# A change to a kernel

A Trainium2 kernel in raw Bass. Each change is traced through the code before it is run; then its result is given, and at the end why.

## The kernel

This version passes the check below. Lines that stand in the diff are not repeated here, as marked.

~~~python
from contextlib import ExitStack
import concourse.bass as bass
from concourse import mybir
F32 = mybir.dt.float32
I32 = mybir.dt.int32
U32 = mybir.dt.uint32
ALU = mybir.AluOpType
ACT = mybir.ActivationFunctionType
P = 128
NF = 26
K = 32
# ... lines 12 to 69 stand in the diff
        def psum(name):
            return ctx.enter_context(nc.psum_tensor(name, [P, 512], F32))
        def sem(name):
            return ctx.enter_context(nc.semaphore(name))
        ids_sb = sb("ids_sb", [P, NT, NF], I32)
        ids_now = [sb(f"ids_now{i}", [P, NF], I32) for i in range(2)]
# ... lines 76 to 89 stand in the diff
        wt1d_sb = sb("wt1d_sb", [DD, H1])
        wt2_sb = sb("wt2_sb", [P, C1, H2])
        wt3_sb = sb("wt3_sb", [P, C2])
        bt1_sb = sb("bt1_sb", [P, C1])
        bt2_sb = sb("bt2_sb", [P, C2])
        b2_sb = sb("b2_sb", [P, 1])
        b2k = sb("b2k", [P, 1])
        dense_sb = sb("dense_sb", [P, NT, DD])
        dense_t = sb("dense_t", [DD, BATCH])
        z_sb = sb("z_sb", [P, 2, P])
        h1_sb = sb("h1_sb", [P, C1, P])
        h2_sb = sb("h2_sb", [P, C2, P])
        y_sb = sb("y_sb", [1, BATCH])
        ring = [psum(f"ring{i}") for i in range(RING)]
        z_ps = psum("z_ps")
        h1_ps = psum("h1_ps")
        h2_ps = psum("h2_ps")
        ids_in = sem("ids_in")
        w1_in = sem("w1_in")
        w2_in = sem("w2_in")
        dense_in = sem("dense_in")
        mlp_in = sem("mlp_in")
        zeroed = sem("zeroed")
# ... lines 113 to 132 stand in the diff
            base = tensor[:]
            return bass.AP(tensor=base.tensor, offset=base.offset + offset,
# ... lines 135 to 140 stand in the diff
            sp.dma_start(ids_sb[:], ids.rearrange("(t p) f -> p t f", p=P)).then_inc(ids_in, 16)
            sp.dma_start(w2_sb, w2).then_inc(w2_in, 16)
            sp.dma_start(w1_sb[:], w1.rearrange("i p q -> i (p q)")).then_inc(w1_in, 16)
            with nc.allow_non_contiguous_dma(reason="one value per partition"):
                sp.dma_start(w1s[:, ONE:ONE + 1], b1.rearrange("(i o) -> i o", o=1)).then_inc(w1_in, 16)
            sp.dma_start(dense_sb[:], dense.rearrange("(t p) d -> p t d", p=P)).then_inc(dense_in, 16)
            sp.dma_start(wt1_sb[:], wt1[0:2 * P, :].rearrange("(c p) n -> p c n", p=P)).then_inc(mlp_in, 16)
            sp.dma_start(wt1d_sb[:], wt1[2 * P:2 * P + DD, :]).then_inc(mlp_in, 16)
            sp.dma_start(wt2_sb[:], wt2.rearrange("(c p) n -> p c n", p=P)).then_inc(mlp_in, 16)
            with nc.allow_non_contiguous_dma(reason="one value per partition"):
                sp.dma_start(wt3_sb[:], wt3.rearrange("(c p) o -> p (c o)", p=P)).then_inc(mlp_in, 16)
# ... lines 152 to 157 stand in the diff
        @block.gpsimd
        def _(pool):
            nc.gpsimd.memset(ident[:], 0.0)
            nc.gpsimd.memset(bd[0][:], 0.0).then_inc(zeroed, 1)
            pool.wait_ge(zeroed, 1)
            nc.gpsimd.affine_select(out=ident[:], in_=ident[:], compare_op=ALU.not_equal, fill=1.0,
                                    base=0, pattern=[[-1, P]], channel_multiplier=1).then_inc(ident_ready, 1)
            pool.wait_ge(ids_in, 16)
            with pool.Fori(0, NT // 2) as i:
                for par in range(2):
                    pool.wait_ge(emb_used[par], i + 1)
                    nc.gpsimd.tensor_copy(ids_now[par][:], ids_sb[:, bass.ds(i * 2 + par, 1), :]
# ... lines 170 to 176 stand in the diff
                                in_offset=bass.IndirectOffsetOnAxis(
                                    ap=ids_now[par][:, f:f + 1].bitcast(U32), axis=0),
                            ).then_inc(gathered[par][x], 16)
        @block.vector
        def _(dve):
            nc.vector.memset(bd[1][:], 0.0).then_inc(cleared_vec, 1)
            nc.vector.memset(pairs[:, :, ONE:ONE + 1], 1.0)
            dve.wait_ge(cleared_vec, 1)
# ... lines 185 to 209 stand in the diff
                nc.vector.tensor_copy(w2t[:, 4 * n:4 * n + m, :].rearrange("i j h -> i (j h)"),
                                      ring_of(n)[:, 0:m * P]).then_inc(emptied_v, 1)
            def transpose_set(x, t, par):
# ... lines 213 to 303 stand in the diff
                return nc.scalar.activation(dst, src, ACT.Copy)
            def fill_block_diagonal(x, t, par):
# ... lines 306 to 323 stand in the diff
                    last = nc.scalar.activation(h1_sb[:, c, :], h1_ps[:, P * c:P * c + P], ACT.Relu,
                                                bias=bt1_sb[:, c:c + 1])
                last.then_inc(h1_ready, 1)
            def empty_h2(t):
                act.wait_ge(h2_done, t + 1)
                for c in range(C2):
                    last = nc.scalar.activation(h2_sb[:, c, :], h2_ps[:, P * c:P * c + P], ACT.Relu,
                                                bias=bt2_sb[:, c:c + 1])
                last.then_inc(h2_ready, 1)
            def empty_y(t):
                act.wait_ge(y_done, t + 1)
                copy(y_sb[:, bass.ds(t * P, P)], h2_ps[0:1, C2 * P:C2 * P + P]).then_inc(y_ready, 1)
            def empty_z(t):
                act.wait_ge(z_done, t + 1)
# ... lines 338 to 359 stand in the diff
                copy(w2t[:, 4 * n:4 * n + m, :].rearrange("i j h -> i (j h)"),
                     ring_of(n)[:, 0:m * P]).then_inc(emptied_s, 1)
            for n in range(DN_FILLS):
                act.wait_ge(fills, DN_FILL0 + n + 1)
                copy(dense_t[:, 4 * P * n:4 * P * n + 4 * P], ring_of(DN_FILL0 + n)[0:DD, :]
# ... lines 365 to 390 stand in the diff
            empty_y(NT - 1)
        @block.tensor
        def _(pe):
            def early_slot(n):
                if n >= RING:
                    if n - RING in BY_VECTOR:
# ... lines 397 to 425 stand in the diff
                for c in range(C1):
                    cols = slice(P * c, P * c + P)
                    pe.matmul(h1_ps[:, cols], wt1_sb[:, 0, cols], z_sb[:, 0, :], start=True, stop=False)
                    pe.matmul(h1_ps[:, cols], wt1_sb[:, 1, cols], z_sb[:, 1, :], start=False, stop=False)
                    mm = pe.matmul(h1_ps[:, cols], wt1d_sb[:, cols], dense_t[:, bass.ds(t * P, P)],
                                   start=False, stop=True)
                mm.then_inc(h1_done, 1)
            def layer2(t):
                pe.wait_ge(h1_ready, t + 1)
                for c in range(C2):
                    for k in range(C1):
                        mm = pe.matmul(h2_ps[:, P * c:P * c + P], wt2_sb[:, k, P * c:P * c + P],
                                       h1_sb[:, k, :], start=(k == 0), stop=(k == C1 - 1))
                mm.then_inc(h2_done, 1)
            def layer3(t):
                pe.wait_ge(h2_ready, t + 1)
                for k in range(C2):
# ... lines 443 to 457 stand in the diff
            pe.wait_ge(w2_in, 16)
            for n in range(W2_FILLS):
                early_slot(n)
                for u in range(min(4, NF - 4 * n)):
                    mm = pe.transpose(ring_of(n)[:, P * u:P * u + P], w2_sb[:, :, 4 * n + u], ident[:])
                mm.then_inc(fills, 1)
            pe.wait_ge(dense_in, 16)
            for n in range(DN_FILLS):
                early_slot(DN_FILL0 + n)
                for u in range(4):
                    mm = pe.transpose(ring_of(DN_FILL0 + n)[0:DD, P * u:P * u + P],
                                      dense_sb[:, 4 * n + u, :], ident[:])
                mm.then_inc(fills, 1)
            pe.wait_ge(w1_folded, 1)
            pe.wait_ge(emptied_v, emptied_by_vector(W2_FILLS - 1))
# ... lines 473 to 497 stand in the diff
            layer3(NT - 1)
def kernel(**inputs):
    import numpy as np
    import concourse.bacc as bacc
    from concourse.bass_utils import run_bass_kernel_spmd
    nc = bacc.Bacc("TRN2", target_bir_lowering=False, num_devices=1)
    arrays = {}
    def dram(name):
        a = np.ascontiguousarray(inputs[name])
        arrays[f"in_{name}"] = a
        return nc.dram_tensor(f"in_{name}", a.shape, mybir.dt.from_np(a.dtype), kind="ExternalInput").ap()
    tables = [dram(f"tbl_{f}") for f in range(26)]
    dense, ids = dram("dense_ctx"), dram("ids")
    mlp = [dram(n) for n in ("W_top1", "b_top1", "W_top2", "b_top2", "W_top3")]
    cin = [dram(n) for n in ("L0_rec_W1", "L0_rec_b1", "L0_rec_W2", "L0_rec_b2")]
    out = nc.dram_tensor("out_y", (dense.shape[0], 1), F32, kind="ExternalOutput").ap()
    dlrm_kernel(nc, dense, ids, tables, *mlp, *cin, out)
    r = run_bass_kernel_spmd(nc, [arrays], core_ids=[0])
    return r.results[0]["out_y"]
~~~

## The check

Each version is built for the chip and then run in the instruction-level simulator with its race detector on. The run must end, and the outputs must be finite and agree with the reference within bounds. A version can fail by a data race, a semaphore race, a deadlock, NaN or inf, wrong values, a read of memory that it has not written, or a refusal by the build. The simulator fills memory that was never written with NaN and refuses most reads of bytes that still belong to an earlier tile.

## Change 1, to the kernel above

~~~diff
--- before.py
+++ after.py
@@ -12,58 +12,63 @@
 NJ = NF + 1
 NG = P // K
 NS = P // NG
-SETS = (15, 6, 5)
-FIRST = (0, 15, 21)
-NA, NB, NC = SETS
-NX = NB + NC
-AA0 = 0
-ONE = 120
-BB0 = 121
-AX0 = 142
-BC0 = AX0 + NX * NA
-CC0 = BC0 + NC * NB
-NP = CC0 + 3 * NC
-AC0 = AX0 + NB * NA
-ROW0 = (0, BB0, AC0)
-ROWS = (BB0, AC0 - BB0, NP - AC0)
-assert NP == 352 and max(ROWS) <= P
-WRAP = (7, 2, 2)
-XE0 = (0, 22, 30)
-XE = 37
-VT0 = (0, 27, 39)
-NVT = 45
-JS = tuple(NJ - f for f in FIRST)
-T0 = (0, JS[0] * P, (JS[0] + JS[1]) * P)
-TLEN = sum(JS) * P
-PER = (4, 8, 16)
-FILLS = tuple(NS // n for n in PER)
-FILL0 = (0, 8, 12)
-NFILL = sum(FILLS)
+SETS = (14, 12)
+FIRST = (0, 14)
+NA, NW = SETS
+def shifts(n):
+    runs = [(0, 0, 0, n)]
+    for d in range(1, (n + 1) // 2):
+        runs += [(d, 0, d, n - d), (d, n - d, 0, d)]
+    if n % 2 == 0:
+        runs.append((n // 2, 0, n // 2, n // 2))
+    return runs
+ONE = 0
+ONE_A = 1
+AA = ONE_A + NA
+WW = AA + NA * (NA + 1) // 2
+ROWS = (WW, NW * (NW + 1) // 2)
+ROW0 = (0, WW)
+NP = sum(ROWS)
+AW = NP
+NV = NP + NW * NA
+assert max(ROWS) <= P and NV <= 512
+WRAP = (NA // 2 - 1, NW // 2 - 1)
+XE0 = (0, NA + WRAP[0])
+XE = XE0[1] + NW + WRAP[1]
+CROSS_W = NW // 2
+CROSS = CROSS_W * NA
+VT0 = (0, NJ)
+VT_CROSS = 2 * NJ
+NVT = VT_CROSS + 2
+PER = 4
+FILLS = NS // PER
+NFILL = 2 * FILLS
 RING = 4
 W2_FILL0, W2_FILLS = 0, 7
 DN_FILL0, DN_FILLS = 7, 2
-V_FILL0, V_FILLS = 9, NF
-VT_FILL0 = V_FILL0 + V_FILLS
-VT_BLOCKS = [(x, j, min(4, JS[x] - j)) for x in range(3) for j in range(0, JS[x], 4)]
-PRE = VT_FILL0 + len(VT_BLOCKS)
-BY_VECTOR = [n for n in range(PRE) if (n < DN_FILL0 and n % 2) or (n >= VT_FILL0 and n % 2)]
+V_FILL0 = 9
+PRE = V_FILL0 + NF
+VT_FILL0 = PRE + NFILL
+VT_BLOCKS = [(x, s, min(4, NJ - s)) for x in range(2) for s in range(0, NJ, 4)] + [(2, 0, 2)]
+TILE1 = VT_FILL0 + len(VT_BLOCKS)
+VT_ROWS = ROWS + (CROSS,)
+BY_VECTOR = [n for n in range(TILE1) if (n < DN_FILL0 and n % 2) or (n >= VT_FILL0 and n % 2)]
 def emptied_by_vector(n):
     return len([f for f in BY_VECTOR if f <= n])
 def emptied_by_scalar(n):
     return n + 1 - emptied_by_vector(n)
-def shifts(n, full):
-    runs = [(0, 0, 0, n)]
-    for d in range(1, full):
-        runs += [(d, 0, d, n - d), (d, n - d, 0, d)]
-    if n % 2 == 0:
-        runs.append((full, 0, full, n // 2))
-    return runs
+def fills_before(t):
+    return PRE if isinstance(t, int) and t == 0 else t * NFILL + (TILE1 - NFILL)
+def emptied_s_at(t, m):
+    if isinstance(t, int) and t == 0:
+        return emptied_by_scalar(PRE + m)
+    return t * NFILL + (TILE1 - NFILL + m + 1 - len(BY_VECTOR))
 def dlrm_kernel(nc, dense, ids, tables, wt1, bt1, wt2, bt2, wt3, w1, b1, w2, b2, out):
     BATCH, DD = dense.shape
     NT = BATCH // P
     H1, H2 = wt1.shape[1], wt2.shape[1]
     C1, C2 = H1 // P, H2 // P
-    assert NT % 2 == 0 and NT >= 4
+    assert NT % 2 == 0 and NT >= 4 and NFILL % RING == 0
     with ExitStack() as ctx:
         def sb(name, shape, dt=F32):
             return ctx.enter_context(nc.sbuf_tensor(name, shape, dt))
@@ -76,14 +81,14 @@
         emb = [sb(f"emb{i}", [P, NF * K]) for i in range(2)]
         xe = sb("xe", [P, XE * NS])
         pairs = sb("pairs", [P, NS, NP])
-        bd = [sb(f"bd{i}", [P, NS, NG, NJ]) for i in range(2)]
-        shared = sb("shared", [P, NF * NP])
-        v = shared
-        prod = shared
-        w2_sb = shared[:, NF * NP - P * NF:NF * NP].rearrange("h (i j) -> h i j", j=NF)
+        bd = [sb(f"bd{i}", [P, NS, NJ, NG]) for i in range(2)]
+        prod = sb("prod", [P, 2, NJ, P])
+        cross_sb = sb("cross_sb", [CROSS, 2, P])
+        v = sb("v", [P, NF * NV])
+        w2_sb = v[:, NF * NV - P * NF:NF * NV].rearrange("h (i j) -> h i j", j=NF)
         w2t = sb("w2t", [P, NF, P])
         w1_sb = sb("w1_sb", [P, NF * NF])
-        w1s = sb("w1s", [P, NP])
+        w1s = sb("w1s", [P, NV])
         vt = sb("vt", [P, NVT, P])
         ident = sb("ident", [P, P])
         wt1_sb = sb("wt1_sb", [P, 2, H1])
@@ -113,20 +118,21 @@
         ident_ready = sem("ident_ready")
         cleared_vec = sem("cleared_vec")
         ids_copied = sem("ids_copied")
-        gathered = [[sem(f"gathered{i}{x}") for x in "abc"] for i in range(2)]
+        gathered = [[sem(f"gathered{i}{x}") for x in "aw"] for i in range(2)]
         emb_used = [sem(f"emb_used{i}") for i in range(2)]
         w1_folded = sem("w1_folded")
         v_folding = sem("v_folding")
         fills = sem("fills")
         emptied_s = sem("emptied_s")
         emptied_v = sem("emptied_v")
-        xe_ready = [sem(f"xe_ready{x}") for x in "abc"]
-        pairs_ready = [sem(f"pairs_ready{x}") for x in "abc"]
+        xe_ready = [sem(f"xe_ready{x}") for x in "aw"]
+        pairs_ready = [sem(f"pairs_ready{x}") for x in "aw"]
         bd_ready = sem("bd_ready")
         b2_scaled = sem("b2_scaled")
         z_done, z_ready = sem("z_done"), sem("z_ready")
         h1_done, h1_ready = sem("h1_done"), sem("h1_ready")
         h2_done, h2_ready = sem("h2_done"), sem("h2_ready")
+        cross_in = sem("cross_in")
         y_done, y_ready = sem("y_done"), sem("y_ready")
         out_done = sem("out_done")
         def view(tensor, offset, dims, part=P):
@@ -135,6 +141,8 @@
                            ap=[[base.ap[0][0], part]] + [[s, c] for s, c in dims])
         def ring_of(n):
             return ring[n % RING]
+        def tile_bank(t, m):
+            return ring_of((PRE if isinstance(t, int) and t == 0 else TILE1) + m)
         block = ctx.enter_context(nc.Block())
         @block.sync
         def _(sp):
@@ -152,6 +160,15 @@
                 sp.dma_start(bt1_sb[:], bt1.rearrange("(c p) -> p c", p=P)).then_inc(mlp_in, 16)
                 sp.dma_start(bt2_sb[:], bt2.rearrange("(c p) -> p c", p=P)).then_inc(mlp_in, 16)
                 sp.dma_start(b2_sb[:], b2.rearrange("(h o) -> h o", o=1)).then_inc(mlp_in, 16)
+            def move_cross(t):
+                sp.wait_ge(emptied_s, emptied_s_at(t, FILLS - 1))
+                for w in range(NW):
+                    r = w % CROSS_W * NA
+                    sp.dma_start(cross_sb[r:r + NA, w // CROSS_W, :],
+                                 prod[ONE_A:ONE_A + NA, 0, 1 + NA + w, :]).then_inc(cross_in, 16)
+            move_cross(0)
+            with sp.Fori(1, NT) as t:
+                move_cross(t)
             sp.wait_ge(y_ready, NT)
             sp.dma_start(out.rearrange("b o -> o b"), y_sb[:]).then_inc(out_done, 16)
             sp.wait_ge(out_done, 16)
@@ -170,7 +187,7 @@
                                           ).then_inc(ids_copied, 1)
                     pool.wait_ge(ids_copied, i * 2 + par + 1)
                     pool.nop(nofuse=True)
-                    for x in range(3):
+                    for x in range(2):
                         for f in range(FIRST[x], FIRST[x] + SETS[x]):
                             pool.indirect_dma_start(
                                 out=emb[par][:, K * f:K * f + K], out_offset=None, in_=tables[f][:, :],
@@ -185,25 +202,23 @@
             dve.wait_ge(zeroed, 1)
             for par in range(2):
                 for g in range(NG - 1):
-                    nc.vector.memset(bd[par][K * g:K * g + K, :, g, NF], 1.0)
-                nc.vector.memset(bd[par][K * (NG - 1):P, :, NG - 1, NF], 1.0).then_inc(emb_used[par], 1)
+                    nc.vector.memset(bd[par][K * g:K * g + K, :, 0, g], 1.0)
+                nc.vector.memset(bd[par][K * (NG - 1):P, :, 0, NG - 1], 1.0).then_inc(emb_used[par], 1)
+            nc.vector.memset(w1s[:, ONE_A:AA], 0.0)
             dve.wait_ge(w1_in, 32)
-            for n, f0, full, c0 in ((NA, 0, 8, AA0), (NB, FIRST[1], 3, BB0), (NC, FIRST[2], 3, CC0)):
-                for d, p, q, m in shifts(n, full):
-                    dst = view(w1s, c0 + d * n + p, [(1, m)])
-                    pq = view(w1_sb, (f0 + p) * NF + f0 + q, [(NF + 1, m)])
-                    qp = view(w1_sb, (f0 + q) * NF + f0 + p, [(NF + 1, m)])
+            for x, c0 in ((0, AA), (1, WW)):
+                for d, p, q, m in shifts(SETS[x]):
+                    dst = view(w1s, c0 + d * SETS[x] + p, [(1, m)])
+                    pq = view(w1_sb, (FIRST[x] + p) * NF + FIRST[x] + q, [(NF + 1, m)])
+                    qp = view(w1_sb, (FIRST[x] + q) * NF + FIRST[x] + p, [(NF + 1, m)])
                     if d == 0:
                         nc.vector.tensor_copy(dst, pq)
                     else:
                         nc.vector.tensor_tensor(dst, pq, qp, ALU.add)
-            nc.vector.tensor_tensor(view(w1s, AX0, [(NA, NX), (1, NA)]),
-                                    view(w1_sb, FIRST[1], [(1, NX), (NF, NA)]),
-                                    view(w1_sb, FIRST[1] * NF, [(NF, NX), (1, NA)]), ALU.add)
-            nc.vector.tensor_tensor(view(w1s, BC0, [(NB, NC), (1, NB)]),
-                                    view(w1_sb, FIRST[1] * NF + FIRST[2], [(1, NC), (NF, NB)]),
-                                    view(w1_sb, FIRST[2] * NF + FIRST[1], [(NF, NC), (1, NB)]),
-                                    ALU.add).then_inc(w1_folded, 1)
+            nc.vector.tensor_tensor(view(w1s, AW, [(NA, NW), (1, NA)]),
+                                    view(w1_sb, NA, [(1, NW), (NF, NA)]),
+                                    view(w1_sb, NA * NF, [(NF, NW), (1, NA)]), ALU.add
+                                    ).then_inc(w1_folded, 1)
             for n in range(1, W2_FILLS, 2):
                 dve.wait_ge(fills, n + 1)
                 m = min(4, NF - 4 * n)
@@ -213,91 +228,65 @@
                 dve.wait_ge(gathered[par][x], (t + (2 - par)) * (8 * SETS[x]))
                 if x == 0:
                     dve.wait_ge(bd_ready, t)
-                    dve.wait_ge(pairs_ready[2], t)
+                    dve.wait_ge(pairs_ready[1], t)
                 src = emb[par][:, K * FIRST[x]:K * (FIRST[x] + SETS[x])]
                 nc.vector.transpose(xe[:, XE0[x] * NS:(XE0[x] + SETS[x]) * NS], src)
                 w0 = XE0[x] + SETS[x]
                 last = nc.vector.transpose(xe[:, w0 * NS:(w0 + WRAP[x]) * NS], src[:, 0:K * WRAP[x]])
                 last.then_inc(xe_ready[x], 1)
                 dve.wait_ge(xe_ready[x], t + 1)
-            def cross(col, n_out, f_out, n_in, f_in):
-                return nc.vector.tensor_tensor(
-                    view(pairs, col, [(NP, NS), (n_in, n_out), (1, n_in)]),
-                    view(xe, f_out * NS, [(1, NS), (NS, n_out), (0, n_in)]),
-                    view(xe, f_in * NS, [(1, NS), (0, n_out), (NS, n_in)]), ALU.mult)
             def within(col, n, f, d0, nd, m):
                 return nc.vector.tensor_tensor(
-                    view(pairs, col, [(NP, NS), (n, nd), (1, m)]),
+                    view(pairs, col + d0 * n, [(NP, NS), (n, nd), (1, m)]),
                     view(xe, f * NS, [(1, NS), (0, nd), (NS, m)]),
                     view(xe, (f + d0) * NS, [(1, NS), (NS, nd), (NS, m)]), ALU.mult)
-            def free_pairs(x, t):
-                if isinstance(t, int) and t == 0:
-                    return
-                dve.wait_ge(fills, t * NFILL + (PRE - NFILL + FILL0[x] + FILLS[x]))
-            def pairs_a(t, par):
-                transpose_set(0, t, par)
-                free_pairs(0, t)
-                within(AA0, NA, XE0[0], 0, 8, NA).then_inc(pairs_ready[0], 1)
-            def pairs_bc(t, par):
-                transpose_set(1, t, par)
-                free_pairs(1, t)
-                within(BB0, NB, XE0[1], 0, 3, NB)
-                within(BB0 + 3 * NB, NB, XE0[1], 3, 1, 3)
-                cross(AX0, NB, XE0[1], NA, XE0[0]).then_inc(pairs_ready[1], 1)
-                transpose_set(2, t, par)
-                free_pairs(2, t)
-                cross(AC0, NC, XE0[2], NA, XE0[0]).then_inc(emb_used[par], 1)
-                cross(BC0, NC, XE0[2], NB, XE0[1])
-                within(CC0, NC, XE0[2], 0, 3, NC).then_inc(pairs_ready[2], 1)
+            def form_pairs(x, t, par):
+                transpose_set(x, t, par)
+                if not (isinstance(t, int) and t == 0):
+                    dve.wait_ge(fills, fills_before(t) - NFILL + (x + 1) * FILLS)
+                if x == 0:
+                    nc.vector.tensor_copy(view(pairs, ONE_A, [(NP, NS), (1, NA)]),
+                                          view(xe, XE0[0] * NS, [(1, NS), (NS, NA)]))
+                n, col = SETS[x], (AA, WW)[x]
+                mm = within(col, n, XE0[x], n // 2, 1, n // 2)
+                if x == 1:
+                    mm.then_inc(emb_used[par], 1)
+                within(col, n, XE0[x], 0, n // 2, n).then_inc(pairs_ready[x], 1)
             def fold(dst_j, dst_col, dst_dims, src_j, src_col, src_dims):
-                dst = view(v, dst_j * NP + dst_col, dst_dims)
-                return nc.vector.tensor_tensor(dst, dst, view(v, src_j * NP + src_col, src_dims), ALU.add)
+                dst = view(v, dst_j * NV + dst_col, dst_dims)
+                return nc.vector.tensor_tensor(dst, dst, view(v, src_j * NV + src_col, src_dims), ALU.add)
             def fold_v():
-                B0, C0 = FIRST[1], FIRST[2]
-                dve.wait_ge(emptied_s, emptied_by_scalar(V_FILL0 + V_FILLS - 1))
+                dve.wait_ge(emptied_s, emptied_by_scalar(V_FILL0 + NF - 1))
                 for half in range(2):
                     if half:
                         dve.wait_ge(v_folding, 1)
-                    for d, p, q, m in shifts(NA, 8):
+                    for d, p, q, m in shifts(NA):
                         if half and d == 0:
                             continue
                         j, a = ((p, q), (q, p))[half]
-                        last = fold(B0, d * NA + p, [(NP, NX), (1, m)], j, AX0 + a, [(NA, NX), (NP + 1, m)])
-                    for d, p, q, m in shifts(NB, 3):
+                        fold(NA, AA + d * NA + p, [(NV, NW), (1, m)], j, AW + a, [(NA, NW), (NV + 1, m)])
+                    for d, p, q, m in shifts(NW):
                         if half and d == 0:
                             continue
-                        j, b = ((p, q), (q, p))[half]
-                        last = fold(C0, BB0 + d * NB + p, [(NP, NC), (1, m)],
-                                    B0 + j, BC0 + b, [(NB, NC), (NP + 1, m)])
-                    dst = [(NP, NC), (NA, NB), (1, NA)]
-                    if half:
-                        last = fold(C0, AX0, dst, 0, BC0, [(NB, NC), (1, NB), (NP, NA)])
-                    else:
-                        last = fold(C0, AX0, dst, B0, AC0, [(NA, NC), (NP, NB), (1, NA)])
-                        for d, p, q, m in shifts(NB, 3):
-                            last = fold(B0 + q, AX0 + p * NA, [(NP + NA, m), (1, NA)],
-                                        0, BB0 + d * NB + p, [(1, m), (NP, NA)])
-                        for d, p, q, m in shifts(NC, 3):
-                            last = fold(C0 + q, AC0 + p * NA, [(NP + NA, m), (1, NA)],
-                                        0, CC0 + d * NC + p, [(1, m), (NP, NA)])
-                            last = fold(C0 + q, BC0 + p * NB, [(NP + NB, m), (1, NB)],
-                                        B0, CC0 + d * NC + p, [(1, m), (NP, NB)])
+                        j, w = ((p, q), (q, p))[half]
+                        last = fold(0, WW + d * NW + p, [(NV, NA), (1, m)],
+                                    NA + j, AW + w * NA, [(1, NA), (NV + NA, m)])
                     last.then_inc(v_folding, 1)
-            pairs_a(0, 0)
+            form_pairs(0, 0, 0)
+            form_pairs(1, 0, 0)
             fold_v()
             for n in [f for f in BY_VECTOR if f >= VT_FILL0]:
-                x, j, m = VT_BLOCKS[n - VT_FILL0]
+                x, b, m = VT_BLOCKS[n - VT_FILL0]
+                b += (0, NJ, VT_CROSS)[x]
                 dve.wait_ge(fills, n + 1)
-                nc.vector.tensor_copy(
-                    vt[0:ROWS[x], VT0[x] + j:VT0[x] + j + m, :].rearrange("r j h -> r (j h)"),
-                    ring_of(n)[0:ROWS[x], 0:m * P]).then_inc(emptied_v, 1)
-            pairs_bc(0, 0)
-            with dve.Fori(0, NT // 2 - 1) as i:
+                nc.vector.tensor_copy(vt[0:VT_ROWS[x], b:b + m, :].rearrange("r j h -> r (j h)"),
+                                      ring_of(n)[0:VT_ROWS[x], 0:m * P]).then_inc(emptied_v, 1)
+            with dve.Fori(1, NT - 1, 2) as t:
                 for u in range(2):
-                    pairs_a(i * 2 + 1 + u, 1 - u)
-                    pairs_bc(i * 2 + 1 + u, 1 - u)
-            pairs_a(NT - 1, 1)
-            pairs_bc(NT - 1, 1)
+                    form_pairs(0, t + u, 1 - u)
+                    form_pairs(1, t + u, 1 - u)
+            form_pairs(0, NT - 1, 1)
+            form_pairs(1, NT - 1, 1)
         @block.scalar
         def _(act):
             def copy(dst, src):
@@ -306,18 +295,17 @@
                 act.wait_ge(xe_ready[x], t + 1)
                 for g in range(NG):
                     rows = slice(K * g, K * g + K)
-                    last = copy(bd[par][rows, :, g, FIRST[x]:FIRST[x] + SETS[x]],
+                    last = copy(bd[par][rows, :, 1 + FIRST[x]:1 + FIRST[x] + SETS[x], g],
                                 xe[rows, XE0[x] * NS:(XE0[x] + SETS[x]) * NS].rearrange(
                                     "p (f s) -> p s f", s=NS))
-                if x == 2:
+                if x == 1:
                     last.then_inc(bd_ready, 1)
             def empty_products(x, t, par):
-                for m in range(FILLS[x]):
-                    act.wait_ge(fills, t * NFILL + (PRE + FILL0[x] + m + 1))
-                    src = ring_of(PRE + par * NFILL + FILL0[x] + m)[0:ROWS[x], 0:PER[x] * NG * JS[x]]
-                    dst = prod[0:ROWS[x], T0[x]:T0[x] + JS[x] * P].rearrange(
-                        "r (j g s) -> r s g j", g=NG, s=NS)[:, m * PER[x]:(m + 1) * PER[x]]
-                    copy(dst, src.rearrange("r (u g j) -> r u g j", g=NG, j=JS[x])).then_inc(emptied_s, 1)
+                for m in range(x * FILLS, (x + 1) * FILLS):
+                    act.wait_ge(fills, fills_before(t) + (m + 1))
+                    src = tile_bank(t, m)[0:ROWS[x], 0:PER * NJ * NG]
+                    dst = view(prod, x * NJ * P + m % FILLS * PER, [(1, PER), (P, NJ), (NS, NG)], ROWS[x])
+                    copy(dst, src.rearrange("r (u j g) -> r u j g", g=NG, j=NJ)).then_inc(emptied_s, 1)
             def empty_h1(t):
                 act.wait_ge(h1_done, t + 1)
                 for c in range(C1):
@@ -338,22 +326,30 @@
                 copy(z_sb[:, 0, :], z_ps[:, P:2 * P])
                 nc.scalar.activation(z_sb[:, 1, :], z_ps[:, 0:P], ACT.Identity,
                                      bias=b2k[:, 0:1]).then_inc(z_ready, 1)
+            def empty_vt():
+                for n in range(VT_FILL0, TILE1):
+                    if n in BY_VECTOR:
+                        continue
+                    x, b, m = VT_BLOCKS[n - VT_FILL0]
+                    b += (0, NJ, VT_CROSS)[x]
+                    act.wait_ge(fills, n + 1)
+                    copy(vt[0:VT_ROWS[x], b:b + m, :].rearrange("r j h -> r (j h)"),
+                         ring_of(n)[0:VT_ROWS[x], 0:m * P]).then_inc(emptied_s, 1)
             def tile(t, par, first=False, last=False):
                 empty_products(0, t, par)
                 if not first:
                     empty_h1(t - 1)
+                    empty_h2(t - 1)
                 empty_products(1, t, par)
-                if not first:
-                    empty_h2(t - 1)
-                empty_products(2, t, par)
-                if not first:
+                if first:
+                    empty_vt()
+                else:
                     empty_y(t - 1)
                 if not last:
                     fill_block_diagonal(0, t + 1, 1 - par)
-                    fill_block_diagonal(1, t + 1, 1 - par)
                 empty_z(t)
                 if not last:
-                    fill_block_diagonal(2, t + 1, 1 - par)
+                    fill_block_diagonal(1, t + 1, 1 - par)
             for n in range(0, W2_FILLS, 2):
                 act.wait_ge(fills, n + 1)
                 m = min(4, NF - 4 * n)
@@ -365,26 +361,18 @@
                      ).then_inc(emptied_s, 1)
             for j in range(NF):
                 act.wait_ge(fills, V_FILL0 + j + 1)
-                copy(v[:, j * NP:j * NP + NP], ring_of(V_FILL0 + j)[:, 0:NP]).then_inc(emptied_s, 1)
+                copy(v[:, j * NV:j * NV + NV], ring_of(V_FILL0 + j)[:, 0:NV]).then_inc(emptied_s, 1)
             act.wait_ge(mlp_in, 7 * 16)
             nc.scalar.mul(b2k[:], b2_sb[:], float(K)).then_inc(b2_scaled, 1)
             act.wait_ge(emb_used[0], 1)
             act.wait_ge(emb_used[1], 1)
             fill_block_diagonal(0, 0, 0)
-            for n in range(VT_FILL0, PRE):
-                if n in BY_VECTOR:
-                    continue
-                x, j, m = VT_BLOCKS[n - VT_FILL0]
-                act.wait_ge(fills, n + 1)
-                copy(vt[0:ROWS[x], VT0[x] + j:VT0[x] + j + m, :].rearrange("r j h -> r (j h)"),
-                     ring_of(n)[0:ROWS[x], 0:m * P]).then_inc(emptied_s, 1)
             fill_block_diagonal(1, 0, 0)
-            fill_block_diagonal(2, 0, 0)
             act.wait_ge(b2_scaled, 1)
             tile(0, 0, first=True)
-            with act.Fori(0, NT // 2 - 1) as i:
+            with act.Fori(1, NT - 1, 2) as t:
                 for u in range(2):
-                    tile(i * 2 + 1 + u, 1 - u)
+                    tile(t + u, 1 - u)
             tile(NT - 1, 1, last=True)
             empty_h1(NT - 1)
             empty_h2(NT - 1)
@@ -397,29 +385,31 @@
                         pe.wait_ge(emptied_v, emptied_by_vector(n - RING))
                     else:
                         pe.wait_ge(emptied_s, emptied_by_scalar(n - RING))
-            def products(x, t, par, first):
+            def products(x, t, par):
                 pe.wait_ge(pairs_ready[x], t + 1)
                 if x == 0:
                     pe.wait_ge(bd_ready, t + 1)
-                n = NG * JS[x]
-                for m in range(FILLS[x]):
-                    if not first or FILL0[x] + m >= RING:
-                        pe.wait_ge(emptied_s, t * NFILL + (emptied_by_scalar(PRE - 1) + FILL0[x] + m - RING + 1))
-                    for u in range(PER[x]):
-                        s = m * PER[x] + u
-                        mm = pe.matmul(ring_of(PRE + par * NFILL + FILL0[x] + m)[0:ROWS[x], u * n:u * n + n],
+                for m in range(x * FILLS, (x + 1) * FILLS):
+                    pe.wait_ge(emptied_s, emptied_s_at(t, m - RING))
+                    for u in range(PER):
+                        s = m % FILLS * PER + u
+                        mm = pe.matmul(tile_bank(t, m)[0:ROWS[x], u * NJ * NG:(u + 1) * NJ * NG],
                                        pairs[:, s, ROW0[x]:ROW0[x] + ROWS[x]],
-                                       bd[par][:, s, :, FIRST[x]:NJ], start=True, stop=True)
+                                       bd[par][:, s].rearrange("p j g -> p (j g)"), start=True, stop=True)
                     mm.then_inc(fills, 1)
             def interactions(t):
-                pe.wait_ge(emptied_s, t * NFILL + (emptied_by_scalar(PRE - 1) + NFILL))
-                z2_terms = [(x, j) for x in range(3) for j in range(JS[x] - 1)]
-                z1_terms = [(x, JS[x] - 1) for x in range(3)]
-                for dst, blocks in ((z_ps[:, 0:P], z2_terms), (z_ps[:, P:2 * P], z1_terms)):
-                    for x, j in blocks:
-                        mm = pe.matmul(dst, vt[0:ROWS[x], VT0[x] + j, :],
-                                       prod[0:ROWS[x], T0[x] + j * P:T0[x] + j * P + P],
-                                       start=(x, j) == blocks[0], stop=(x, j) == blocks[-1])
+                pe.wait_ge(emptied_s, emptied_s_at(t, NFILL - 1))
+                for x in range(2):
+                    for s in range(1, NJ):
+                        pe.matmul(z_ps[:, 0:P], vt[0:ROWS[x], VT0[x] + s, :], prod[0:ROWS[x], x, s, :],
+                                  start=(x, s) == (0, 1), stop=(x, s) == (1, NJ - 1))
+                for x in range(2):
+                    pe.matmul(z_ps[:, P:2 * P], vt[0:ROWS[x], VT0[x], :], prod[0:ROWS[x], x, 0, :],
+                              start=x == 0, stop=False)
+                pe.wait_ge(cross_in, (t + 1) * (16 * NW))
+                for c in range(2):
+                    mm = pe.matmul(z_ps[:, P:2 * P], vt[0:CROSS, VT_CROSS + c, :], cross_sb[:, c, :],
+                                   start=False, stop=c == 1)
                 mm.then_inc(z_done, 1)
             def layer1(t):
                 pe.wait_ge(z_ready, t + 1)
@@ -443,15 +433,32 @@
                     mm = pe.matmul(h2_ps[0:1, C2 * P:C2 * P + P], wt3_sb[:, k:k + 1], h2_sb[:, k, :],
                                    start=(k == 0), stop=(k == C2 - 1))
                 mm.then_inc(y_done, 1)
+            def turn_v():
+                pe.wait_ge(v_folding, 2)
+                for k, (x, b, m) in enumerate(VT_BLOCKS):
+                    early_slot(VT_FILL0 + k)
+                    for u in range(m):
+                        if x == 2:
+                            src = w1s[:, AW + u * CROSS:AW + (u + 1) * CROSS]
+                        elif b + u == 0:
+                            src = w1s[:, ROW0[x]:ROW0[x] + ROWS[x]]
+                        else:
+                            c = (b + u - 1) * NV + ROW0[x]
+                            src = v[:, c:c + ROWS[x]]
+                        mm = pe.transpose(ring_of(VT_FILL0 + k)[0:VT_ROWS[x], P * u:P * u + P], src, ident[:])
+                    mm.then_inc(fills, 1)
+                pe.wait_ge(emptied_v, emptied_by_vector(TILE1 - 1))
+                pe.wait_ge(emptied_s, emptied_by_scalar(TILE1 - 1))
+                pe.wait_ge(mlp_in, 7 * 16)
             def tile(t, par, first=False):
-                products(0, t, par, first)
+                products(0, t, par)
                 if not first:
                     layer1(t - 1)
-                products(1, t, par, first)
-                if not first:
+                products(1, t, par)
+                if first:
+                    turn_v()
+                else:
                     layer2(t - 1)
-                products(2, t, par, first)
-                if not first:
                     layer3(t - 1)
                 interactions(t)
             pe.wait_ge(ident_ready, 1)
@@ -473,25 +480,12 @@
             pe.wait_ge(emptied_s, emptied_by_scalar(W2_FILLS - 1))
             for j in range(NF):
                 early_slot(V_FILL0 + j)
-                pe.matmul(ring_of(V_FILL0 + j)[:, 0:NP], w2t[:, j, :], w1s[:],
+                pe.matmul(ring_of(V_FILL0 + j)[:, 0:NV], w2t[:, j, :], w1s[:],
                           start=True, stop=True).then_inc(fills, 1)
-            pe.wait_ge(v_folding, 2)
-            for k, (x, j0, m) in enumerate(VT_BLOCKS):
-                early_slot(VT_FILL0 + k)
-                for u in range(m):
-                    j = FIRST[x] + j0 + u
-                    src = w1s if j == NF else v
-                    c0 = ROW0[x] if j == NF else j * NP + ROW0[x]
-                    mm = pe.transpose(ring_of(VT_FILL0 + k)[0:ROWS[x], P * u:P * u + P],
-                                      src[:, c0:c0 + ROWS[x]], ident[:])
-                mm.then_inc(fills, 1)
-            pe.wait_ge(emptied_v, emptied_by_vector(PRE - 1))
-            pe.wait_ge(emptied_s, emptied_by_scalar(PRE - 1))
-            pe.wait_ge(mlp_in, 7 * 16)
             tile(0, 0, first=True)
-            with pe.Fori(0, NT // 2 - 1) as i:
+            with pe.Fori(1, NT - 1, 2) as t:
                 for u in range(2):
-                    tile(i * 2 + 1 + u, 1 - u)
+                    tile(t + u, 1 - u)
             tile(NT - 1, 1)
             layer1(NT - 1)
             layer2(NT - 1)
~~~

### Trace

1. The diff in its order.
 - Constants: SETS (14, 12), row layout, ring numbering, helpers `fills_before` and `emptied_s_at`, an added assert.
 - Buffers: `bd` becomes [P, NS, NJ, NG]. `shared` splits into `prod` and `v`, with `w2_sb` in the tail of `v`. `cross_sb` is new; `w1s` is NV wide.
 - Semaphores: `gathered`, `xe_ready`, `pairs_ready` have two members each; `cross_in` is new. `tile_bank` is new.
 - SP: `move_cross`, 12 DMAs per tile. Pool: two sets.
 - Vector: `w1s` memset and folding, `form_pairs`, `fold_v`, copies into `vt`, loop start.
 - Scalar: `fill_block_diagonal`, `empty_products`, `empty_vt`, the order inside `tile`, the prologue.
 - Tensor: `products`, `interactions`, `turn_v`, the order inside `tile`, loops.

2. Constants. AA = 15, WW = 15 + 105 = 120, ROWS = (120, 78), NP = 198, AW = 198, NV = 198 + 168 = 366. XE0 = (0, 20), XE = 37. FILLS = 8, NFILL = 16, PRE = 35, VT_FILL0 = 51, 15 VT blocks, TILE1 = 66. Both asserts hold, and 16 % 4 = 0. A fill uses 4·27·4 = 432 columns of a 512-column bank.

3. Space. The code bounds the unseen shapes: two DN fills of four give NT = 8; one bank for `h1_ps` gives H1 ≤ 512; `h2_ps` gives C2 ≤ 3; DD ≤ 128. Bytes per partition: ids 832 + 208, emb 6656, xe 4736, pairs 25344, bd 27648, prod 27648, cross_sb 1024, v 38064, w2t 13312, w1_sb 2704, w1s 1464, vt 28672, ident 512, MLP weights at most 12288, small vectors 48, dense pair at most 8192, z/h1/h2 at most 4608, y 4096. The sum is at most 208056, against about 212992 usable by the Trainium skill's SBUF page. It fits. PSUM holds 4 + 3 banks.

4. Is all of `w1s` written before the V matmuls? Column 0 comes from the b1 DMA, 1–14 from `nc.vector.memset(w1s[:, ONE_A:AA], 0.0)`, 15–119 and 120–197 from the two `shifts` passes, 198–365 from the AW add. `dve.wait_ge(w1_in, 32)` precedes `w1_folded`, so PE sees every column.

5. Do the pair columns line up? For n = 14, `within(col, 14, 0, 0, 7, 14)` reaches xe slot 6 + 13 = 19, the last wrap slot. The half run writes columns 98–104 of the 105. For n = 12 the top slot is 20 + 5 + 11 = 36 of 37. `shifts` names the same p and q.

6. `fold_v`: half 0 adds v[p+i][AW + q+i + 14w] to v[14+w][AA + 14d + p+i], the term x_p·x_q·x_w; half 1 swaps p and q. The second fold does the same for two W members. Sources lie in AW columns, which no fold writes, and the halves are separated by `dve.wait_ge(v_folding, 1)`. The arithmetic is right.

7. Does `w2_sb` inside `v` survive until it is read? The first copy into `v` waits for fill 10, and the seven fills that transpose `w2_sb` precede it on PE. The Trainium skill's tensor-engine page says matmuls complete in program order, so those reads are over.

8. Cross path. `move_cross(0)` waits `emptied_s` ≥ 36 + 7 − 3 = 40, the count after fill 42, so `prod` set 0 is complete. Twelve DMAs give 192, and PE waits (t+1)·192, the full count, which is what the DMA page asks for. Could ScalarE overwrite `prod` early? Its tile t+1 copies follow `empty_z(t)`, which needs `z_done`, which follows the `cross_in` wait. That also protects `cross_sb`.

9. Tile 0 counts. BY_VECTOR is 1, 3, 5 and 51, 53, …, 65, eleven fills. PE product m = 0 waits `emptied_by_scalar(31)` = 29. ScalarE's `tile(0)` empties fills 35–42, then 43–50, reaching 48, with no layer work because `first` is set. Then PE runs `turn_v`, VectorE has folded, and `empty_vt` and the vector copies take fills 51–65. `emptied_s` reaches 66 − 11 = 55. PE then runs `interactions(0)`, and ScalarE runs `empty_z(0)` and the block diagonals for tile 1. VectorE's tile 1 waits are fills ≥ 66 − 16 + 8 = 58 and then 66, both met. Tile 0 ends.

10. Tile 1 on PE. `products(0, 1, 1)` issues fills 66–73; product m waits 56 + m − 4, so m = 7 waits 59, met by 55 plus ScalarE's first four empties. `layer1(0)` follows, then `products(1, t, par)`, and only after that, in the `else:` branch, `layer2(t - 1)`.

11. Tile 1 on ScalarE. `empty_products(0, t, par)` brings `emptied_s` to 63. Next come `empty_h1(t - 1)` and, newly placed, `empty_h2(t - 1)`, both before `empty_products(1, t, par)`. `empty_h2(0)` begins with `act.wait_ge(h2_done, t + 1)`, here `h2_done` ≥ 1.

12. Can PE reach `layer2(0)` with ScalarE standing there? In `products(1, 1, 1)` m runs 8 to 15. The wait is `emptied_s_at(1, m - 4)` = 56 + m − 4. For m = 8, 9, 10, 11 it is 60, 61, 62, 63, all met. For m = 12 it is 64. The 64th increment is ScalarE's copy of fill m = 8, the first of `empty_products(1, 1, 1)`, behind `empty_h2(0)`.

13. Does anything else raise either semaphore? `h2_done` is raised only by `mm.then_inc(h2_done, 1)` in `layer2`, which PE reaches after m = 15. `emptied_s` is raised by ScalarE only; VectorE raises `emptied_v`. The removed arrangement had `empty_h2` after `empty_products(1)`, and its third set followed layer 2 on both engines. Now eight fills of set 1 meet a ring of four banks, with layer 2 on opposite sides of the set. The cycle closes: PE waits for 64 from ScalarE, and ScalarE waits for `h2_done` from PE.

14. The other engines cannot break it. VectorE in tile 2 comes to need later `fills`, SP's `move_cross(1)` completes at 63, and Pool only gathers.

15. Remaining operands: `empty_products` uses a partition dim and three more; the matmul's `bd[par][:, s]` is 108 contiguous elements; `vt` rows of 120, 78 and 84 are all written before use. Nothing there fails earlier.

16. Weighing: setup and tile 0 trace clean for space, order and values. The stop at tile 1, product m = 12, depends on no timing, since both waits are fixed in program order on their engines. The forecast is a hang: PE stuck at `emptied_s` ≥ 64 and ScalarE at `h2_done` ≥ 1.

Verdict before the run: it deadlocks (chance of passing: 3 in 100).

### Result

The version deadlocked.

~~~text
DeadlockException: Deadlock detected!
simulate(): machine quiescent with 25 timeline(s) still parked — deadlock:
  Core 0: ACT waits for PE, PE waits for ACT.
  The program has branches, so an instruction said to be still to come may never run.
  Core 0: ACT is stuck at I-705 (Activation, kernel.py:318): h2_done (Sem130) is 0 and must be >= 1. PE I-1388 (Matmult, kernel.py:427) would add 1, but comes 26 instructions after I-1355, where PE is stuck; 3 more instructions would add to it.
  Cor
~~~

## Trying a fix

Steps 10 to 13 found this fault. The message's `h2_done` (Sem130) at 0 is the `empty_h2(0)` wait of step 11. PE I-1388 at line 427 is the `layer2` increment, 26 instructions beyond I-1355, likely step 12's wait for 64. The printed message is cut.

~~~diff
--- before.py
+++ after.py
@@ -340,9 +340,9 @@
                 if not first:
                     empty_h1(t - 1)
-                    empty_h2(t - 1)
                 empty_products(1, t, par)
                 if first:
                     empty_vt()
                 else:
+                    empty_h2(t - 1)
                     empty_y(t - 1)
                 if not last:
~~~

ScalarE now empties all eight set 1 fills before waiting for `h2_done`, so PE finishes `products(1)` and reaches `layer2`. `empty_h2` then releases `layer3`, and `empty_y` follows in the same order on both engines. No count or buffer changes. The remaining risk is a wrong value or a race in the cross path from tile 1 on, which the stop hid; its waits trace as ordered, so a pass is likely. Chance of passing: 88 in 100.

The patched version passed the check.

The run bears out the cause: with `empty_h2(t - 1)` behind `empty_products(1, t, par)`, the cycle is gone and no second fault shows in the simulator; the patched version was not run on a chip. The patch cures the fault. It gives up emptying layer 2 ahead of set 1 on ScalarE. Moving `layer2(t - 1)` ahead of `products(1, t, par)` on PE would also break the cycle by the order of the waits, but it was not run.

## Why change 1 failed

The deciding rule comes from the code: each engine meets its waits in program order, and a product fill waits for `emptied_s` before it takes a bank again. Before the change, `empty_h2` and `layer2` both stood after the second product set, so no stage wait separated a set's fills from the copies that free its banks.

A chip would hang too: the cycle depends on no timing (not run).

The trace in hindsight. Step 12 decided it, with steps 10 and 11 supplying the order on each engine. Its count holds when recounted: 16 + 66 − 16 + 8 + 1 − 11 = 64.

Step 3 rests on shapes that are bounded rather than printed. The first result supports the setup: ScalarE got as far as `empty_h2(0)`, which follows its wait for `h1_done`, so PE had run `layer1(0)` and nothing stopped the build or tile 0. It does not settle the values of `fold_v` in step 6; the patched version, which keeps those lines and passed, does so for the simulator.

To carry over. When product sets are merged or stage calls reordered on two engines that share a ring of banks, count the fills the producer must issue before its next stage against the free banks, and check that the consumer empties enough of them before it waits for that stage.
